# Loading the last expert's context in two parts and redividing the sum-of-squares work behind the weight scale between the Scalar and Vector engines

A Trainium2 kernel in raw Bass, reviewed for correctness before it was run.

## The reference

~~~python
import numpy as np
import jax
import jax.numpy as jnp
def _softmax(x, axis=-1):
    return jax.nn.softmax(x, axis=axis)
def _gelu(x):
    return jax.nn.gelu(x, approximate=True)
def _silu(x):
    return jax.nn.silu(x)
def _sigmoid(x):
    return jax.nn.sigmoid(x)
def _layernorm(x, axis=-1, eps=1e-05):
    m = jnp.mean(x, axis=axis, keepdims=True)
    v = jnp.var(x, axis=axis, keepdims=True)
    return (x - m) / jnp.sqrt(v + eps)
def _scatter_add(tgt, idx, src, axis=0):
    return tgt.at[idx].add(src)
def _segment_sum(src, seg, n):
    return jax.ops.segment_sum(src, seg, n)
kernel_name = 'mk_flamingo_gated_d1_seqx_r4_602039'
def setup_inputs(seed: int=0):
    np.random.seed(seed)
    _w = jnp.asarray
    def _rec_inputs():
        import jax
        import jax.numpy as jnp
        _rk = jax.random.key(seed)
        x = -0.000125 + 0.9999 * jax.random.normal(jax.random.fold_in(_rk, 1), (4, 512, 512), jnp.float32)
        _lenS = 512 - jax.random.randint(jax.random.fold_in(_rk, 7), (4,), 0, max(1, 512 // 4) + 1, jnp.int32)
        _lenS2 = 512 - jax.random.randint(jax.random.fold_in(_rk, 8), (4,), 0, max(1, 512 // 4) + 1, jnp.int32)
        itok_BxS_13_99985 = jax.random.randint(jax.random.fold_in(_rk, 11), (4, 512), 13, 99986, jnp.int32)
        _ctx_2048P = jax.random.normal(jax.random.fold_in(_rk, 12), (4, 16, 512), jnp.float32)
        _ctx_2048c = jax.random.dirichlet(jax.random.fold_in(_rk, 512), 0.3 * jnp.ones((16,), jnp.float32), (4, 512))
        _ctx_2048t = jnp.einsum('bsk,bkd->bsd', _ctx_2048c, _ctx_2048P)
        _ctx_2048t = _ctx_2048t * jax.lax.rsqrt(jnp.mean(jnp.square(_ctx_2048t)) + 1e-12) * 0.953939
        ctx_2048 = 6.82029e-06 + 0.0200006 * (_ctx_2048t + 0.3 * jax.random.normal(jax.random.fold_in(_rk, 612), (4, 512, 512), jnp.float32))
        _g = jax.random.normal(jax.random.fold_in(_rk, 9001), (2, 1), jnp.float32)
        _g = jnp.sign(_g) * jnp.maximum(jnp.abs(_g), 1.0) + (_g == 0) * 1.0
        g_xattn = _g[0]
        g_ffn = _g[1]
        return (x, itok_BxS_13_99985, ctx_2048, g_xattn, g_ffn)
    x, itok_BxS_13_99985, ctx_2048, g_xattn, g_ffn = _rec_inputs()
    def _L0_xattn_setup():
        import jax, jax.numpy as jnp
        import numpy as np
        B, S, D = (4, 1024, 512)
        E = 4
        F = 2048 // E
        VOCAB = 25000
        key = jax.random.key(seed)
        k1, k2, k3, k4, k5 = jax.random.split(key, 5)
        hidden_states = jax.random.normal(k1, (B, S, D), dtype=jnp.float32)
        token_ids = jax.random.randint(k2, (B, S), 0, VOCAB, dtype=jnp.int64)
        Wg = jax.random.normal(k3, (E, F, D), dtype=jnp.float32) * 0.02
        Wu = jax.random.normal(k4, (E, F, D), dtype=jnp.float32) * 0.02
        Wd = jax.random.normal(k5, (E, D, F), dtype=jnp.float32) * 0.02
        return {'hidden_states': hidden_states, 'token_ids': token_ids, 'Wg': Wg, 'Wu': Wu, 'Wd': Wd}
    _L0_xattn_all = _L0_xattn_setup()
    _L0_xattn_in = {k: v for k, v in _L0_xattn_all.items() if k in ()}
    del _L0_xattn_all
    def _L0_ffn_setup():
        import jax, jax.numpy as jnp
        import numpy as np
        QMAX = 127.0
        QMIN = -128.0
        key = jax.random.key(seed)
        k1, k2, k3 = jax.random.split(key, 3)
        B, N, D, O = (4, 1024, 512, 512)
        x = jax.random.normal(k1, (B, N, D), dtype=jnp.float32)
        weight = jax.random.normal(k2, (O, D), dtype=jnp.float32)
        bias = jax.random.normal(k3, (O,), dtype=jnp.float32)
        return {'x': x, 'weight': weight, 'bias': bias}
    _L0_ffn_all = _L0_ffn_setup()
    _L0_ffn_in = {k: v for k, v in _L0_ffn_all.items() if k in ('weight', 'bias')}
    del _L0_ffn_all
    return {'x': x, 'itok_BxS_13_99985': itok_BxS_13_99985, 'ctx_2048': ctx_2048, 'g_xattn': g_xattn, 'g_ffn': g_ffn, 'L0_ffn_weight': _L0_ffn_in['weight'], 'L0_ffn_bias': _L0_ffn_in['bias']}
def reference(x, itok_BxS_13_99985, ctx_2048, g_xattn, g_ffn, L0_ffn_weight, L0_ffn_bias):
    import jax
    import jax.numpy as jnp
    def _L0_xattn_ref(hidden_states, token_ids, Wg, Wu, Wd):
        import jax, jax.numpy as jnp
        import numpy as np
        B, S, D = (4, 1024, 512)
        E = 4
        F = 2048 // E
        VOCAB = 25000
        tokens_per_expert = VOCAB // E
        tid = jnp.clip(token_ids, 0, VOCAB - 1)
        expert_ids = jnp.minimum(tid // tokens_per_expert, E - 1)
        out = jnp.zeros_like(hidden_states)
        for e in range(E):
            g = jax.nn.silu(jnp.einsum('bsd,fd->bsf', hidden_states, Wg[e]))
            u = jnp.einsum('bsd,fd->bsf', hidden_states, Wu[e])
            y = jnp.einsum('bsf,df->bsd', g * u, Wd[e])
            out = jnp.where((expert_ids == e)[..., None], y, out)
        return out
    def _L0_ffn_ref(x, weight, bias):
        import jax, jax.numpy as jnp
        import numpy as np
        QMAX = 127.0
        QMIN = -128.0
        w_max = jnp.clip(jnp.max(jnp.abs(weight), axis=1, keepdims=True), 1e-08, None)
        w_scale = w_max / QMAX
        w_q = jnp.clip(jnp.round(weight / w_scale), QMIN, QMAX).astype(jnp.int8)
        w_scale = w_scale.squeeze(1).astype(jnp.float32)
        x_max = jnp.max(jnp.abs(x), axis=2, keepdims=True)
        x_scale = jnp.maximum(x_max / QMAX, 1e-12)
        x_q = jnp.clip(jnp.round(x / x_scale), QMIN, QMAX).astype(jnp.int8)
        acc = jnp.einsum('bnd,od->bno', x_q.astype(jnp.int32), w_q.astype(jnp.int32))
        y = acc.astype(jnp.float32) * x_scale.astype(jnp.float32) * w_scale[None, None, :]
        y = y + bias
        return y.astype(x.dtype)
    x = x + jnp.tanh(g_xattn[0]) * _L0_xattn_ref(_layernorm(x, axis=-1), itok_BxS_13_99985, ctx_2048, ctx_2048, ctx_2048)
    x = x + jnp.tanh(g_ffn[0]) * _L0_ffn_ref(_layernorm(x, axis=-1), L0_ffn_weight, L0_ffn_bias)
    return x
_drawn_inputs = setup_inputs
def setup_inputs(seed=0):
    import zlib
    import numpy as np
    out = dict(_drawn_inputs(seed))
    spreads = {}
    factors = {}
    for name, (base, spread) in spreads.items():
        noise = np.random.default_rng([zlib.crc32(name.encode()), seed]).standard_normal(out[name].shape)
        drawn = base * np.exp(spread * noise) if base else spread * noise
        out[name] = jnp.asarray(drawn.astype(out[name].dtype))
    for name, factor in factors.items():
        out[name] = (out[name] * factor).astype(out[name].dtype)
    return out
~~~

## The kernel before

This version passed the check below.

Parts that the change does not touch are left out, as marked.

~~~python
import concourse.bass as bass
from concourse import mybir
from contextlib import ExitStack
def routed_swiglu_and_int8_ffn(nc, x, token_ids, ctx, g_xattn, g_ffn, ffn_weight, ffn_bias, out):
    f32, f16, bf16 = mybir.dt.float32, mybir.dt.float16, mybir.dt.bfloat16
    i32, i16 = mybir.dt.int32, mybir.dt.int16
    ALU, ACT, AX = mybir.AluOpType, mybir.ActivationFunctionType, mybir.AxisListType
    P = 128
    B, S, D = x.shape
    N = B * S
    E = ctx.shape[0]
    VOCAB = 25000
    PER_EXPERT = VOCAB // E
    C = N // P
    K = D // P
    NT = N // P + E - 1
    EPS = 1e-5
    QMAX = 127.0
    ROUND = 1.5 * 2.0 ** 23
    XN_SCALE = 2.0 ** 10
    UNITS = E * K
    x_rows = x.rearrange("b s d -> (b s) d")
    out_rows = out.rearrange("b s d -> (b s) d")
    es = ExitStack()
    with es:
        def sb(name, shape, dt):
            return es.enter_context(nc.sbuf_tensor(name, shape, dt))
        def sem(name):
            return es.enter_context(nc.semaphore(name))
        ids = sb("ids", [P, C], i32)
        ge = sb("ge", [P, E + 1, C], bf16)
        onehot = sb("onehot", [P, E, C], bf16)
        before = sb("before", [P, P], bf16)
        ones_bf = sb("ones_bf", [P, P], bf16)
        ones_f = sb("ones_f", [P, P], f32)
        ident = sb("ident", [P, P], f32)
        ident_bf = sb("ident_bf", [P, P], bf16)
        iota_lane = sb("iota_lane", [P, P], f32)
        iota_tile = sb("iota_tile", [P, NT], f32)
        token_no = sb("token_no", [P, C], f32)
        keep = sb("keep", [P, E, C], f32)
        counts = sb("counts", [P, 2, E, C], f32)
        upto = sb("upto", [P, E, C], f32)
        tiles_i = sb("tiles_i", [P, 2, E], i32)
        tiles_to = sb("tiles_to", [P, E], f32)
        first_tile = sb("first_tile", [P, E], f32)
        rank_a = sb("rank_a", [P, E, C], f32)
        rank_b = sb("rank_b", [P, E, C], f32)
        slot_f = sb("slot_f", [P, C], f32)
        slot = sb("slot", [P, C], i32)
        lane_i = sb("lane_i", [P, C], i32)
        tile_i = sb("tile_i", [P, C], i32)
        lane_hot = sb("lane_hot", [P, C, P], f16)
        tile_hot = sb("tile_hot", [P, C, NT], f32)
        tile_tok = sb("tile_tok", [P, C, NT], f16)
        past = sb("past", [P, E - 1, NT], f32)
        tile_expert = sb("tile_expert", [P, NT], i32)
        gather_row = sb("gather_row", [P, NT], i32)
        no_token = sb("no_token", [P, NT], f32)
        scatter_row = sb("scatter_row", [P, NT], i32)
        ctx_sb = sb("ctx_sb", [P, E, K, D], f32)
        ctx_sq = sb("ctx_sq", [P, K * D], bf16)
        ctx_sq_half = sb("ctx_sq_half", [P, K // 2 * D], bf16)
        row_norm = sb("row_norm", [P, E + 1], f32)
        norm_top = sb("norm_top", [P, 8], f32)
        pow2 = sb("pow2", [P, 8], f32)
        inv_w, w_scale, inv_h, a_scale, y_scale = (pow2[:, n:n + 1] for n in range(5))
        wt = sb("wt", [P, E * 2 * K * D], f16)
        gates = sb("gates", [P, 4], f32)
        half = sb("half", [P, 1], f32)
        half_silu = sb("half_silu", [P, 1], f32)
        ffn_sb = sb("ffn_sb", [P, K, D], f32)
        ffn_max = sb("ffn_max", [P, K], f32)
        ffn_step = sb("ffn_step", [P, K], f32)
        ffn_inv = sb("ffn_inv", [P, K], f32)
        ffn_round = sb("ffn_round", [P, K, D], f32)
        ffn_diag = sb("ffn_diag", [P, K, P], f32)
        ffn_t = sb("ffn_t", [P, K, D], bf16)
        step_row = sb("step_row", [P, D], f32)
        bias_in = sb("bias_in", [P, D], f32)
        bias_row = sb("bias_row", [P, D], f32)
        xg = sb("xg", [P, NT, D], f32)
        two = {}
        for name, dt in [("xn", f32), ("s", f32), ("a", f32), ("x1", f32), ("xc", f32), ("t", f32),
                         ("x1b", f32), ("yt", f32), ("o", f32), ("xcopy", f32), ("sq1_out", bf16), ("sq2_out", bf16),
                         ("xhi", f16), ("xlo", f16), ("ahi", f16), ("alo", f16), ("q", bf16)]:
            two[name] = [sb(f"{name}{b}", [P, D], dt) for b in range(2)]
        small = [sb(f"small{b}", [P, 14], f32) for b in range(2)]
        row_now = [sb(f"row_now{b}", [P, 1], i32) for b in range(2)]
        def col(b, n, w=1):
            return small[b][:, n:n + w]
        SUM1, NM1, SQ1, VE1, RS1, SUM2, NM2, SQ2, VE2, RS2, AMAX, XS, REC, RTOT = range(14)
        bank = {n: es.enter_context(nc.psum_tensor(f"ps_{n}", [P, D], f32))
                for n in ("xT", "h", "aT", "y", "q", "acc", "u0", "u1")}
        SLOT_COLS = D // 2
        H_BANK_FREE = 11
        UNIT_BANKS = [bank[n] for n in ("u0", "u1", "aT", "y", "h", "acc")]
        ids_in, gates_in, ffn_in = sem("ids_in"), sem("gates_in"), sem("ffn_in")
        ctx_in = [sem(f"ctx_in{e}") for e in range(E)]
        consts = sem("consts")
        BEFORE_INIT, IDENT_INIT, KEEP_INIT, ONES_BF, TOKEN_NO, BEFORE, KEEP, IOTA_LANE, IOTA_TILE, IDENT, \
            ONES_F, HALF, IDENT_BF = range(1, 14)
        route = sem("route")
        ONEHOT, SLOT_HOT, GATHER_ROW, SCATTER_ROW, TILE_EXPERT = 2, 15, 16, 18, 21
        tile_hot_done = sem("tile_hot_done")
        ranked, slotted = sem("ranked"), sem("slotted")
        tanh_done = sem("tanh_done")
        squared, squared_half = sem("squared"), sem("squared_half")
        norm, norm_pe = sem("norm"), sem("norm_pe")
        W_SCALED, H_A_SCALED = 6, 9
        unit_t, unit_hi, unit_lo = sem("unit_t"), sem("unit_hi"), sem("unit_lo")
        ffn_maxed, ffn_stepped, ffn_inverse = sem("ffn_maxed"), sem("ffn_stepped"), sem("ffn_inverse")
        ffn_rounded, ffn_tr, ffn_ready = sem("ffn_rounded"), sem("ffn_tr"), sem("ffn_ready")
        bias_ready, step_row_ready = sem("bias_ready"), sem("step_row_ready")
        gathered_first = [sem(f"gathered{n}") for n in range(7)]
        gathered_rest = sem("gathered_rest")
        names = ("sum1 nm1 sq1 ve1 rs1 xn_ready xT_ready xhi_ready xlo_ready h_ready silu_ready a_ready "
                 "aT_ready ahi_ready alo_ready y_ready x1_ready nm2 xc_ready sq2 ve2 rs2 amax_ready "
                 "step_ready rec_ready rtot_ready t_ready tT_ready q_ready acc_ready yt_ready "
                 "x1b_ready o_ready row_ready")
        R = {n: sem(n) for n in names.split()}
        last_o_ready = sem("last_o_ready")
        scattered = [sem("scattered0"), sem("scattered1")]
        def after(eng, s, n):
            if not (isinstance(n, int) and n <= 0):
                eng.wait_ge(s, n)
        EARLY = len(gathered_first)
        LOOP0, LOOP1, LAST = 6, 14, NT + 5
        UNROLL = 4
        assert UNROLL % 2 == 0 and (LOOP1 - LOOP0) % UNROLL == 0 and LOOP1 + 2 <= NT
        def steps(eng, stages):
            for i in range(LOOP0):
                stages(i, i)
            with eng.Fori(0, (LOOP1 - LOOP0) // UNROLL) as n:
                for u in range(UNROLL):
                    stages(n * UNROLL + (LOOP0 + u), LOOP0 + u)
            for i in range(LOOP1, LAST):
                stages(i, i)
        def is_step(i, n):
            return isinstance(i, int) and i == n
        def is_last(t):
            return is_step(t, NT - 1)
        def y_bank(t):
            return bank["u0" if is_last(t) else "y"]
        def summed_by_dve(t):
            return isinstance(t, int) and t >= NT - 3
        def output_rows(t, b):
            return two["yt" if isinstance(t, int) and t >= NT - 2 else "o"][b]
        FFN_STEP = K - 1
        STATISTICS_AFTER = (3, 5, 15)
        def prepared(t):
            return isinstance(t, int) and t < len(STATISTICS_AFTER)
        def exists(t):
            return not isinstance(t, int) or 0 <= t < NT
        block = es.enter_context(nc.Block())
        @block.sync
        def _(sp):
            sp.dma_start(ids[:, :], token_ids.rearrange("b s -> (b s)").rearrange("(p c) -> p c", c=C))\
              .then_inc(ids_in, 16)
            for e in range(E):
                sp.dma_start(ctx_sb[:, e, :, :], ctx[e, :, :].rearrange("(c p) j -> p c j", p=P))\
                  .then_inc(ctx_in[e], 16)
            sp.wait_ge(gathered_first[2], 16)
            sp.dma_start(ffn_sb[:, :, :], ffn_weight.rearrange("(c p) j -> p c j", p=P)).then_inc(ffn_in, 16)
            sp.dma_start(bias_in[:, :], ffn_bias.rearrange("(a d) -> a d", a=1).to_broadcast([P, D]))\
              .then_inc(ffn_in, 16)
        @block.gpsimd
        def _(gp):
            gp.memset(before[:, :], 1.0).then_inc(consts, 1)
            gp.memset(ident[:, :], 0.0).then_inc(consts, 1)
            gp.memset(keep[:, :, :], 1.0).then_inc(consts, 1)
            gp.memset(ones_bf[:, :], 1.0).then_inc(consts, 1)
            gp.iota(token_no[:, :], [[1, C]], base=1, channel_multiplier=C,
                    allow_small_or_imprecise_dtypes=True).then_inc(consts, 1)
            gp.wait_ge(consts, KEEP_INIT)
            gp.affine_select(out=before[:, :], in_=before[:, :], compare_op=ALU.is_gt, fill=0.0, base=0,
                             pattern=[[1, P]], channel_multiplier=-1).then_inc(consts, 1)
            gp.affine_select(out=keep[:, :, :], in_=keep[:, :, :], compare_op=ALU.not_equal, fill=0.0,
                             base=0, pattern=[[0, E], [1, C]], channel_multiplier=0).then_inc(consts, 1)
            gp.iota(iota_lane[:, :], [[1, P]], base=0, channel_multiplier=0,
                    allow_small_or_imprecise_dtypes=True).then_inc(consts, 1)
            gp.iota(iota_tile[:, :], [[1, NT]], base=0, channel_multiplier=0,
                    allow_small_or_imprecise_dtypes=True).then_inc(consts, 1)
            gp.affine_select(out=ident[:, :], in_=ident[:, :], compare_op=ALU.not_equal, fill=1.0, base=0,
                             pattern=[[-1, P]], channel_multiplier=1).then_inc(consts, 1)
            gp.memset(ones_f[:, :], 1.0).then_inc(consts, 1)
            gp.memset(half[:, :], -0.5).then_inc(consts, 1)
            gp.wait_ge(consts, IDENT)
            gp.tensor_copy(ident_bf[:, :], ident[:, :]).then_inc(consts, 1)
            def gather(t):
                s = gathered_first[t] if t < EARLY else gathered_rest
                gp.indirect_dma_start(xg[:, t, :], None, x_rows,
                                      bass.IndirectOffsetOnAxis(ap=gather_row[:, t:t + 1], axis=0))\
# ... lines 194 to 214 left out
            def stages(i, ip):
# ... lines 216 to 228 left out
                if exists(i - 5):
                    rows = row_now[(ip - 5) % 2][:, :]
                    if drained:
                        gp.wait_ge(last_o_ready, i - 5 - (NT - 3) + 1)
                        rows = scatter_row[:, i - 5:i - 4]
                    gp.indirect_dma_start(out_rows, bass.IndirectOffsetOnAxis(ap=rows, axis=0),
                                          output_rows(i - 5, (ip - 5) % 2)[:, :], None, bounds_check=N - 1,
                                          oob_is_err=False).then_inc(scattered[(ip - 5) % 2], 16)
                t, b = i - 2, ip % 2
                if exists(t) and not (isinstance(t, int) and t >= NT - 2):
                    x1_rstd(t, b)
                t, b = i - 4, ip % 2
                if exists(t) and not summed_by_dve(t):
                    if is_step(t, 0):
                        gp.wait_ge(route, SCATTER_ROW)
                    if not (isinstance(t, int) and t < 2):
                        gp.wait_ge(scattered[b], 8 * (t - b))
                    after(gp, R["yt_ready"], t + 1)
                    after(gp, R["x1b_ready"], t + 1)
                    gp.tensor_tensor(two["o"][b][:, :], two["yt"][b][:, :], two["x1b"][b][:, :], ALU.add)\
                      .then_inc(R["o_ready"], 1)
                    gp.tensor_copy(row_now[b][:, :], scatter_row[:, bass.ds(t, 1)]).then_inc(R["row_ready"], 1)
                t, b = i + 2, ip % 2
                if exists(t) and not prepared(t):
                    x_rstd(t, b)
            steps(gp, stages)
            gp.wait_ge(scattered[0], 16 * ((NT + 1) // 2))
            gp.wait_ge(scattered[1], 16 * (NT // 2))
        @block.scalar
        def _(act):
            act.dma_start(gates[:, 0:1], g_xattn.rearrange("(a n) -> a n", a=1).to_broadcast([P, 1]))\
               .then_inc(gates_in, 16)
            act.dma_start(gates[:, 1:2], g_ffn.rearrange("(a n) -> a n", a=1).to_broadcast([P, 1]))\
               .then_inc(gates_in, 16)
            act.wait_ge(gates_in, 32)
            act.activation(gates[:, 2:4], gates[:, 0:2], ACT.Tanh).then_inc(tanh_done, 1)
            act.wait_ge(consts, HALF)
            act.activation(half_silu[:, :], half[:, :], ACT.Silu)
            def square_ctx(e, chunks):
                act.wait_ge(ctx_in[e], 16)
                after(act, squared, e)
                act.activation(ctx_sq[:, 0:chunks * D], ctx_sb[:, e, 0:chunks, :].rearrange("p c j -> p (c j)"),
                               ACT.Square, accum_out=row_norm[:, e:e + 1]).then_inc(squared, 1)
            def x_sum(t, b):
                if isinstance(t, int) and t < EARLY:
                    act.wait_ge(gathered_first[t], 16)
                elif is_step(t, EARLY):
                    act.wait_ge(gathered_rest, 16 * (NT - EARLY))
                act.activation(two["xcopy"][b][:, :], xg[:, bass.ds(t, 1), :].rearrange("p a d -> p (a d)"),
                               ACT.Copy, accum_out=col(b, SUM1)).then_inc(R["sum1"], 1)
            def x_square(t, b):
                after(act, R["nm1"], t + 1)
                act.activation(two["sq1_out"][b][:, :], two["xcopy"][b][:, :], ACT.Square, bias=col(b, NM1),
                               accum_out=col(b, SQ1)).then_inc(R["sq1"], 1)
            def x_high(t, b):
                after(act, R["xT_ready"], t + 1)
                after(act, R["h_ready"], t - 1)
                act.activation(two["xhi"][b][:, :], bank["xT"][:, :], ACT.Copy).then_inc(R["xhi_ready"], 1)
            for e in range(E - 1):
                square_ctx(e, K)
            square_ctx(E - 1, K // 2)
            x_sum(0, 0)
            x_square(0, 0)
            x_sum(1, 1)
            x_square(1, 1)
            act.wait_ge(norm, W_SCALED)
            for n in range(UNITS):
                e, j = n // K, n % K
                act.wait_ge(unit_t, n + 1)
                o = ((e * 2 + 0) * K + j) * D
                if n == 2:
                    x_high(0, 0)
                act.activation(wt[:, o:o + D], UNIT_BANKS[n % len(UNIT_BANKS)][:, :], ACT.Copy,
                               scale=w_scale).then_inc(unit_hi, 1)
            x_sum(2, 0)
            x_square(2, 0)
            act.wait_ge(norm, H_A_SCALED)
            def stages(i, ip):
                t, b = i + 2, ip % 2
                if exists(t) and not prepared(t):
                    x_sum(t, b)
                t, b = i - 2, ip % 2
                if exists(t):
                    after(act, R["nm2"], t + 1)
                    act.activation(two["xc"][b][:, :], two["x1"][b][:, :], ACT.Identity, bias=col(b, NM2))\
                       .then_inc(R["xc_ready"], 1)
                if is_step(i, FFN_STEP + 1):
                    for m in range(2):
                        act.wait_ge(ffn_tr, m + 1)
                        act.activation(ffn_t[:, 2 * m:2 * m + 2, :].rearrange("p c j -> p (c j)"),
                                       bank[("u0", "u1")[m]][:, :].bitcast(i16), ACT.Copy).then_inc(ffn_ready, 1)
                t, b = i, ip % 2
# ... lines 321 to 327 left out
                t, b = i - 2, ip % 2
                if exists(t):
                    after(act, R["xc_ready"], t + 1)
                    act.activation(two["sq2_out"][b][:, :], two["xc"][b][:, :], ACT.Square,
                                   accum_out=col(b, SQ2)).then_inc(R["sq2"], 1)
                t, b = i, ip % 2
                if exists(t):
                    after(act, R["aT_ready"], t + 1)
                    after(act, R["y_ready"], t - 1)
                    act.activation(two["ahi"][b][:, :], bank["aT"][:, :], ACT.Copy, scale=a_scale)\
                       .then_inc(R["ahi_ready"], 1)
                t, b = i - 3, (ip - 3) % 2
                if exists(t):
                    after(act, R["tT_ready"], t + 1)
                    after(act, R["acc_ready"], t - 1)
                    act.activation(two["q"][b][:, :], bank["q"][:, 0:D // 2].bitcast(i16), ACT.Copy)\
                       .then_inc(R["q_ready"], 1)
                t, b = i + 2, ip % 2
                if exists(t) and not prepared(t):
                    x_square(t, b)
            steps(act, stages)
        @block.tensor
        def _(pe):
            pe.wait_ge(consts, BEFORE)
            pe.wait_ge(route, ONEHOT)
            acc = bank["acc"]
            hot = onehot[:, :, :].rearrange("p e c -> p (e c)")
            pe.matmul(acc[:, 0:E * C], before[:, :], hot, start=True, stop=True)
            pe.matmul(acc[:, E * C:2 * E * C], ones_bf[:, :], hot, start=True, stop=True).then_inc(ranked, 1)
            def unit(n):
                e, j = n // K, n % K
                pe.wait_ge(ctx_in[e], 16)
                if n >= len(UNIT_BANKS):
                    pe.wait_ge(unit_lo, n - len(UNIT_BANKS) + 1)
                ps = UNIT_BANKS[n % len(UNIT_BANKS)]
                for c in range(K):
                    mm = pe.transpose(ps[:, c * P:(c + 1) * P], ctx_sb[:, e, c, j * P:(j + 1) * P], ident[:, :])
                mm.then_inc(unit_t, 1)
            pe.wait_ge(consts, IDENT)
            for n in range(len(UNIT_BANKS) - 1):
                unit(n)
            pe.wait_ge(route, SLOT_HOT)
            for c in range(C):
                mm = pe.matmul(acc[:, SLOT_COLS:SLOT_COLS + NT], lane_hot[:, c, :], tile_tok[:, c, :],
                               start=(c == 0), stop=(c == C - 1))
            mm.then_inc(slotted, 1)
            def turn(bank_out, src):
                for c in range(K):
                    mm = pe.transpose(bank_out[:, c * P:(c + 1) * P], src[:, c * P:(c + 1) * P], ident[:, :])
                return mm
            def turn_x(t, b):
                after(pe, R["xn_ready"], t + 1)
                after(pe, R["xlo_ready"], t)
                turn(bank["xT"], two["xn"][b]).then_inc(R["xT_ready"], 1)
            pe.wait_ge(norm, 1)
            pe.transpose(bank["q"][0:1, 0:P], norm_top[:, 0:1], ident[:, :]).then_inc(norm_pe, 1)
            pe.wait_ge(norm, 2)
            pe.wait_ge(consts, ONES_F)
            pe.matmul(bank["q"][:, P:P + 1], ones_f[0:1, :], norm_top[0:1, 1:2], start=True, stop=True)\
              .then_inc(norm_pe, 1)
            turn_x(0, 0)
            pe.wait_ge(route, TILE_EXPERT)
            for n in range(len(UNIT_BANKS) - 1, UNITS):
                unit(n)
            def product(bank_out, hi, lo, w0, chunks=range(K)):
                for c in chunks:
                    w_hi, w_lo = (wt[:, bass.ds(w0 + (part * K + c) * D, D)] for part in range(2))
                    lhs_hi, lhs_lo = hi[:, c * P:(c + 1) * P], lo[:, c * P:(c + 1) * P]
# ... lines 396 to 404 left out
            def ffn_weight_turned():
# ... lines 406 to 415 left out
                pe.matmul(bank["acc"][:, :], ones_f[:, :], ffn_diag[:, :, :].rearrange("p c j -> p (c j)"),
                          start=True, stop=True).then_inc(ffn_tr, 1)
            def second_product(t, b, w0, chunks):
                if 0 in chunks:
                    after(pe, R["alo_ready"], t + 1)
                    if not is_last(t):
                        after(pe, R["x1_ready"], t)
                last = product(y_bank(t), two["ahi"][b], two["alo"][b], w0, chunks)
                if K - 1 in chunks:
                    last.then_inc(R["y_ready"], 1)
            def int8_product(t, b):
# ... lines 427 to 479 left out
        def _(dve):
# ... lines 481 to 498 left out
            step_done(dve.tensor_tensor_scan(upto[:, :, :].rearrange("p e c -> p (e c)"),
                                             keep[:, :, :].rearrange("p e c -> p (e c)"),
                                             counts[:, 1, :, :].rearrange("p e c -> p (e c)"),
                                             0.0, ALU.mult, ALU.add))
            step_done(dve.tensor_scalar(tiles_i[:, 0, :], upto[:, :, C - 1], float(P - 1), None, ALU.add))
            step_done(dve.tensor_scalar(tiles_i[:, 1, :], tiles_i[:, 0, :], 7, None,
                                        ALU.arith_shift_right))
            step_done(dve.tensor_tensor_scan(tiles_to[:, :], keep[:, 0, 1:1 + E], tiles_i[:, 1, :],
                                             0.0, ALU.mult, ALU.add))
            dve.tensor_tensor(first_tile[:, :], tiles_to[:, :], tiles_i[:, 1, :], ALU.subtract)
            step_done(dve.tensor_tensor(rank_a[:, :, :], upto[:, :, :], counts[:, 1, :, :], ALU.subtract))
            step_done(dve.tensor_tensor(rank_b[:, :, :], rank_a[:, :, :], counts[:, 0, :, :], ALU.add))
            step_done(dve.scalar_tensor_tensor(out=rank_a[:, :, :],
                                               in0=first_tile[:, :].unsqueeze(2).to_broadcast([P, E, C]),
                                               scalar=float(P), in1=rank_b[:, :, :],
                                               op0=ALU.mult, op1=ALU.add))
            step_done(dve.tensor_tensor(rank_b[:, :, :], rank_a[:, :, :], onehot[:, :, :], ALU.mult))
            step_done(dve.tensor_reduce(slot_f[:, :], rank_b[:, :, :].rearrange("p e c -> p c e"), AX.X, ALU.add))
            step_done(dve.tensor_copy(slot[:, :], slot_f[:, :]))
# ... lines 518 to 526 left out
            step_done(dve.tensor_tensor(tile_tok[:, :, :], tile_hot[:, :, :],
                                        token_no[:, :].unsqueeze(2).to_broadcast([P, C, NT]), ALU.mult),
                      SLOT_HOT)
            dve.wait_ge(slotted, 1)
            slots = bank["acc"][:, SLOT_COLS:SLOT_COLS + NT]
            step_done(dve.tensor_scalar(gather_row[:, :], slots, 1.0, 0.0, ALU.subtract, ALU.max), GATHER_ROW)
            step_done(dve.tensor_scalar(no_token[:, :], slots, 0.0, 2.0 * N, ALU.is_equal, ALU.mult))
            step_done(dve.scalar_tensor_tensor(out=scatter_row[:, :], in0=slots, scalar=1.0,
                                               in1=no_token[:, :], op0=ALU.subtract, op1=ALU.add),
# ... lines 536 to 543 left out
            def first_residual(t, b):
                after(dve, R["y_ready"], t + 1)
                after(dve, R["x1b_ready"], t - 1)
                dve.scalar_tensor_tensor(out=two["x1"][b][:, :], in0=y_bank(t)[:, :], scalar=y_scale,
                                         in1=row(t), op0=ALU.mult, op1=ALU.add,
                                         accum_out=col(b, SUM2)).then_inc(R["x1_ready"], 1)
                after(dve, R["x1_ready"], t + 1)
                dve.tensor_scalar(col(b, NM2), col(b, SUM2), -1.0 / D, None, ALU.mult).then_inc(R["nm2"], 1)
            def x1_amax(t, b):
                after(dve, R["xc_ready"], t + 1)
                dve.tensor_reduce(col(b, AMAX), two["xc"][b][:, :], AX.X, ALU.max,
                                  apply_absolute_value=True).then_inc(R["amax_ready"], 1)
            def x1_var(t, b):
                after(dve, R["sq2"], t + 1)
                dve.tensor_scalar(col(b, VE2), col(b, SQ2), QMAX * QMAX / D, QMAX * QMAX * EPS,
                                  ALU.mult, ALU.add).then_inc(R["ve2"], 1)
            def x_mean(t, b):
                after(dve, R["sum1"], t + 1)
                dve.tensor_scalar(col(b, NM1), col(b, SUM1), -1.0 / D, None, ALU.mult).then_inc(R["nm1"], 1)
            def x_var(t, b):
                after(dve, R["sq1"], t + 1)
                dve.tensor_scalar(col(b, VE1), col(b, SQ1), 1.0 / (D * XN_SCALE ** 2), EPS / XN_SCALE ** 2,
                                  ALU.mult, ALU.add).then_inc(R["ve1"], 1)
            def x_norm(t, b):
                after(dve, R["rs1"], t + 1)
                after(dve, R["xT_ready"], t - 1)
                dve.tensor_scalar(two["xn"][b][:, :], row(t), col(b, NM1), col(b, RS1), ALU.add, ALU.mult)\
                   .then_inc(R["xn_ready"], 1)
            def x_low(t, b):
                after(dve, R["xhi_ready"], t + 1)
                dve.tensor_tensor(two["xlo"][b][:, :], bank["xT"][:, :], two["xhi"][b][:, :], ALU.subtract)\
                   .then_inc(R["xlo_ready"], 1)
            dve.wait_ge(ctx_in[E - 1], 16)
            dve.scalar_tensor_tensor(out=ctx_sq_half[:, :],
                                     in0=ctx_sb[:, E - 1, K // 2:, :].rearrange("p c j -> p (c j)"), scalar=1.0,
                                     in1=ctx_sb[:, E - 1, K // 2:, :].rearrange("p c j -> p (c j)"),
                                     op0=ALU.mult, op1=ALU.mult,
                                     accum_out=row_norm[:, E:E + 1]).then_inc(squared_half, 1)
            dve.wait_ge(squared, E)
            dve.wait_ge(squared_half, 1)
            dve.tensor_reduce(norm_top[:, 0:1], row_norm[:, :], AX.X, ALU.max).then_inc(norm, 1)
            x_mean(0, 0)
            dve.wait_ge(norm_pe, 1)
            dve.tensor_reduce(norm_top[0:1, 1:2], bank["q"][0:1, 0:P], AX.X, ALU.max).then_inc(norm, 1)
            dve.wait_ge(norm_pe, 2)
            dve.tensor_scalar(norm_top[:, 2:3], bank["q"][:, P:P + 1], 1e-12, None, ALU.max).then_inc(norm, 1)
            dve.wait_ge(norm, 3)
            dve.tensor_scalar(pow2[:, 5:6].bitcast(i32), norm_top[:, 2:3].bitcast(i32), 24, 23,
                              ALU.logical_shift_right, ALU.logical_shift_left).then_inc(norm, 1)
            dve.wait_ge(norm, 4)
            dve.reciprocal(pow2[:, 6:7], pow2[:, 5:6]).then_inc(norm, 1)
            dve.wait_ge(norm, 5)
            dve.tensor_scalar(w_scale, pow2[:, 6:7], 2.0 ** (14 - 65), None, ALU.mult).then_inc(norm, 1)
            dve.wait_ge(norm, W_SCALED)
            x_var(0, 0)
            x_mean(1, 1)
            dve.reciprocal(inv_w, w_scale).then_inc(norm, 1)
            dve.tensor_scalar(a_scale, w_scale, 2.0 ** -22 / XN_SCALE, None, ALU.mult).then_inc(norm, 1)
            dve.wait_ge(norm, 8)
            dve.tensor_scalar(inv_h, inv_w, 1.0 / XN_SCALE, None, ALU.mult).then_inc(norm, 1)
            dve.tensor_scalar(pow2[:, 7:8], inv_w, inv_w, 2.0 ** 22, ALU.mult, ALU.mult).then_inc(norm, 1)
            dve.wait_ge(norm, 10)
            dve.wait_ge(tanh_done, 1)
            dve.tensor_scalar(y_scale, pow2[:, 7:8], inv_w, gates[:, 2:3], ALU.mult, ALU.mult).then_inc(norm, 1)
            x_norm(0, 0)
            x_var(1, 1)
            for n in range(UNITS):
                if n == 3:
                    x_low(0, 0)
                e, j = n // K, n % K
                dve.wait_ge(unit_hi, n + 1)
                hi, lo = (((e * 2 + part) * K + j) * D for part in range(2))
                dve.scalar_tensor_tensor(out=wt[:, lo:lo + D], in0=UNIT_BANKS[n % len(UNIT_BANKS)][:, :],
                                         scalar=w_scale, in1=wt[:, hi:hi + D],
                                         op0=ALU.mult, op1=ALU.subtract).then_inc(unit_lo, 1)
                if n == UNITS - 3:
                    x_mean(2, 0)
            x_var(2, 0)
            def stages(i, ip):
# ... lines 623 to 628 left out
                if is_step(i, FFN_STEP + 1):
                    dve.wait_ge(ffn_tr, 3)
                    dve.tensor_scalar(step_row[:, :], bank["acc"][:, :], gates[:, 3:4], None, ALU.mult)\
                       .then_inc(step_row_ready, 1)
                t, b = i + 2, ip % 2
# ... lines 634 to 639 left out
                if exists(t):
                    after(dve, R["silu_ready"], t + 1)
                    after(dve, R["aT_ready"], t - 1)
                    dve.tensor_tensor(two["a"][b][:, :], bank["h"][:, :], two["s"][b][:, :], ALU.mult)\
                       .then_inc(R["a_ready"], 1)
                t, b = i + 1, (ip + 1) % 2
# ... lines 646 to 655 left out
                if exists(t):
                    after(dve, R["acc_ready"], t + 1)
                    if is_last(t):
                        dve.wait_ge(last_o_ready, 1)
                    else:
                        after(dve, R["o_ready"], t - 1)
                    dve.scalar_tensor_tensor(out=two["yt"][b][:, :], in0=bank["acc"][:, :], scalar=col(b, XS),
                                             in1=step_row[:, :], op0=ALU.mult, op1=ALU.mult)\
                       .then_inc(R["yt_ready"], 1)
                t, b = i, ip % 2
                if exists(t):
                    after(dve, R["ahi_ready"], t + 1)
                    dve.scalar_tensor_tensor(out=two["alo"][b][:, :], in0=bank["aT"][:, :], scalar=a_scale,
                                             in1=two["ahi"][b][:, :], op0=ALU.mult, op1=ALU.subtract)\
                       .then_inc(R["alo_ready"], 1)
                t, b = i - 2, ip % 2
                if exists(t):
                    after(dve, R["rs2"], t + 1)
                    after(dve, R["amax_ready"], t + 1)
                    after(dve, R["yt_ready"], t - 1)
                    dve.tensor_scalar(col(b, XS), col(b, AMAX), col(b, RS2), 1e-12, ALU.mult, ALU.max)\
                       .then_inc(R["step_ready"], 1)
                t, b = i - 2, ip % 2
                if exists(t):
                    after(dve, R["step_ready"], t + 1)
                    dve.reciprocal(col(b, REC), col(b, XS)).then_inc(R["rec_ready"], 1)
                    after(dve, R["rec_ready"], t + 1)
                    dve.tensor_scalar(col(b, RTOT), col(b, REC), col(b, RS2), QMAX, ALU.mult, ALU.mult)\
                       .then_inc(R["rtot_ready"], 1)
                    if is_step(i, NT):
# ... lines 686 to 689 left out
                    dve.tensor_scalar(two["t"][b][:, :], two["xc"][b][:, :], col(b, RTOT), ROUND,
                                      ALU.mult, ALU.add).then_inc(R["t_ready"], 1)
                t, b = i - 4, ip % 2
                if exists(t) and summed_by_dve(t):
# ... lines 694 to 702 left out
            def ffn_prepare(c):
# ... lines 704 to 707 left out
                dve.tensor_scalar(ffn_step[:, c:c + 1], ffn_max[:, c:c + 1], 1e-8, 1.0 / QMAX, ALU.max,
                                  ALU.mult).then_inc(ffn_stepped, 1)
                dve.wait_ge(ffn_stepped, c + 1)
                dve.reciprocal(ffn_inv[:, c:c + 1], ffn_step[:, c:c + 1]).then_inc(ffn_inverse, 1)
                dve.tensor_scalar(ffn_diag[:, c, :], ident[:, :], ffn_step[:, c:c + 1], None, ALU.mult)
                dve.wait_ge(ffn_inverse, c + 1)
                dve.tensor_scalar(ffn_round[:, c, :], ffn_sb[:, c, :], ffn_inv[:, c:c + 1], ROUND,
                                  ALU.mult, ALU.add).then_inc(ffn_rounded, 1)
                if c == 0:
                    dve.tensor_scalar(bias_row[:, :], bias_in[:, :], gates[:, 3:4], None, ALU.mult)\
                       .then_inc(bias_ready, 1)
            steps(dve, stages)
_INS = ['x', 'itok_BxS_13_99985', 'ctx_2048', 'g_xattn', 'g_ffn', 'L0_ffn_weight', 'L0_ffn_bias']
_OUTS = [((4, 512, 512), 'float32')]
def kernel(**inputs):
# ... lines 723 to 728 left out
    for name in _INS:
        a = _np.ascontiguousarray(inputs[name])
        arrays[f"in_{name}_dram"] = a
        args.append(nc.dram_tensor(f"in_{name}_dram", a.shape, _mybir.dt.from_np(a.dtype), kind="ExternalInput").ap())
    for i, (shape, dtype) in enumerate(_OUTS):
        dt = _mybir.dt.from_np(_np.dtype(dtype))
        args.append(nc.dram_tensor(f"out_{i}_dram", shape, dt, kind="ExternalOutput").ap())
# ... lines 736 to 740 left out
~~~

## The change

The weight scale depends on the largest sum of squares over the context, and the last expert's block arrives last, so its squaring sits on the critical path. The change splits that block's load into two DMAs, so that the Scalar engine can square the first two row chunks while the other two are still arriving. The remaining half is then shared: the Scalar engine squares chunk 2 and the Vector engine chunk 3. Each piece has its own column of `row_norm`, and the final maximum covers all six columns.

~~~diff
--- before.py
+++ after.py
@@ -59,10 +59,10 @@
         no_token = sb("no_token", [P, NT], f32)
         scatter_row = sb("scatter_row", [P, NT], i32)
         ctx_sb = sb("ctx_sb", [P, E, K, D], f32)
         ctx_sq = sb("ctx_sq", [P, K * D], bf16)
-        ctx_sq_half = sb("ctx_sq_half", [P, K // 2 * D], bf16)
-        row_norm = sb("row_norm", [P, E + 1], f32)
+        ctx_sq_part = sb("ctx_sq_part", [P, D], bf16)
+        row_norm = sb("row_norm", [P, E + 2], f32)
         norm_top = sb("norm_top", [P, 8], f32)
         pow2 = sb("pow2", [P, 8], f32)
         inv_w, w_scale, inv_h, a_scale, y_scale = (pow2[:, n:n + 1] for n in range(5))
         wt = sb("wt", [P, E * 2 * K * D], f16)
@@ -104,9 +104,9 @@
         ONEHOT, SLOT_HOT, GATHER_ROW, SCATTER_ROW, TILE_EXPERT = 2, 15, 16, 18, 21
         tile_hot_done = sem("tile_hot_done")
         ranked, slotted = sem("ranked"), sem("slotted")
         tanh_done = sem("tanh_done")
-        squared, squared_half = sem("squared"), sem("squared_half")
+        squared, squared_last = sem("squared"), sem("squared_last")
         norm, norm_pe = sem("norm"), sem("norm_pe")
         W_SCALED, H_A_SCALED = 6, 9
         unit_t, unit_hi, unit_lo = sem("unit_t"), sem("unit_hi"), sem("unit_lo")
         ffn_maxed, ffn_stepped, ffn_inverse = sem("ffn_maxed"), sem("ffn_stepped"), sem("ffn_inverse")
@@ -157,10 +157,11 @@
         def _(sp):
             sp.dma_start(ids[:, :], token_ids.rearrange("b s -> (b s)").rearrange("(p c) -> p c", c=C))\
               .then_inc(ids_in, 16)
             for e in range(E):
-                sp.dma_start(ctx_sb[:, e, :, :], ctx[e, :, :].rearrange("(c p) j -> p c j", p=P))\
-                  .then_inc(ctx_in[e], 16)
+                rows = ctx[e, :, :].rearrange("(c p) j -> p c j", p=P)
+                for c in (slice(0, K),) if e < E - 1 else (slice(0, K // 2), slice(K // 2, K)):
+                    sp.dma_start(ctx_sb[:, e, c, :], rows[:, c, :]).then_inc(ctx_in[e], 16)
             sp.wait_ge(gathered_first[2], 16)
             sp.dma_start(ffn_sb[:, :, :], ffn_weight.rearrange("(c p) j -> p c j", p=P)).then_inc(ffn_in, 16)
             sp.dma_start(bias_in[:, :], ffn_bias.rearrange("(a d) -> a d", a=1).to_broadcast([P, D]))\
               .then_inc(ffn_in, 16)
@@ -263,13 +264,13 @@
             act.wait_ge(gates_in, 32)
             act.activation(gates[:, 2:4], gates[:, 0:2], ACT.Tanh).then_inc(tanh_done, 1)
             act.wait_ge(consts, HALF)
             act.activation(half_silu[:, :], half[:, :], ACT.Silu)
-            def square_ctx(e, chunks):
-                act.wait_ge(ctx_in[e], 16)
-                after(act, squared, e)
-                act.activation(ctx_sq[:, 0:chunks * D], ctx_sb[:, e, 0:chunks, :].rearrange("p c j -> p (c j)"),
-                               ACT.Square, accum_out=row_norm[:, e:e + 1]).then_inc(squared, 1)
+            def square_ctx(n, e, c0, c1, dmas):
+                act.wait_ge(ctx_in[e], 16 * dmas)
+                after(act, squared, n)
+                act.activation(ctx_sq[:, 0:(c1 - c0) * D], ctx_sb[:, e, c0:c1, :].rearrange("p c j -> p (c j)"),
+                               ACT.Square, accum_out=row_norm[:, n:n + 1]).then_inc(squared, 1)
             def x_sum(t, b):
                 if isinstance(t, int) and t < EARLY:
                     act.wait_ge(gathered_first[t], 16)
                 elif is_step(t, EARLY):
@@ -284,10 +285,11 @@
                 after(act, R["xT_ready"], t + 1)
                 after(act, R["h_ready"], t - 1)
                 act.activation(two["xhi"][b][:, :], bank["xT"][:, :], ACT.Copy).then_inc(R["xhi_ready"], 1)
             for e in range(E - 1):
-                square_ctx(e, K)
-            square_ctx(E - 1, K // 2)
+                square_ctx(e, e, 0, K, 1)
+            square_ctx(E - 1, E - 1, 0, K // 2, 1)
+            square_ctx(E, E - 1, K // 2, K - 1, 2)
             x_sum(0, 0)
             x_square(0, 0)
             x_sum(1, 1)
             x_square(1, 1)
@@ -355,9 +357,9 @@
             pe.matmul(acc[:, 0:E * C], before[:, :], hot, start=True, stop=True)
             pe.matmul(acc[:, E * C:2 * E * C], ones_bf[:, :], hot, start=True, stop=True).then_inc(ranked, 1)
             def unit(n):
                 e, j = n // K, n % K
-                pe.wait_ge(ctx_in[e], 16)
+                pe.wait_ge(ctx_in[e], 16 if e < E - 1 else 32)
                 if n >= len(UNIT_BANKS):
                     pe.wait_ge(unit_lo, n - len(UNIT_BANKS) + 1)
                 ps = UNIT_BANKS[n % len(UNIT_BANKS)]
                 for c in range(K):
@@ -572,16 +574,14 @@
             def x_low(t, b):
                 after(dve, R["xhi_ready"], t + 1)
                 dve.tensor_tensor(two["xlo"][b][:, :], bank["xT"][:, :], two["xhi"][b][:, :], ALU.subtract)\
                    .then_inc(R["xlo_ready"], 1)
-            dve.wait_ge(ctx_in[E - 1], 16)
-            dve.scalar_tensor_tensor(out=ctx_sq_half[:, :],
-                                     in0=ctx_sb[:, E - 1, K // 2:, :].rearrange("p c j -> p (c j)"), scalar=1.0,
-                                     in1=ctx_sb[:, E - 1, K // 2:, :].rearrange("p c j -> p (c j)"),
-                                     op0=ALU.mult, op1=ALU.mult,
-                                     accum_out=row_norm[:, E:E + 1]).then_inc(squared_half, 1)
-            dve.wait_ge(squared, E)
-            dve.wait_ge(squared_half, 1)
+            dve.wait_ge(ctx_in[E - 1], 32)
+            dve.scalar_tensor_tensor(out=ctx_sq_part[:, :], in0=ctx_sb[:, E - 1, K - 1, :], scalar=1.0,
+                                     in1=ctx_sb[:, E - 1, K - 1, :], op0=ALU.mult, op1=ALU.mult,
+                                     accum_out=row_norm[:, E + 1:E + 2]).then_inc(squared_last, 1)
+            dve.wait_ge(squared, E + 1)
+            dve.wait_ge(squared_last, 1)
             dve.tensor_reduce(norm_top[:, 0:1], row_norm[:, :], AX.X, ALU.max).then_inc(norm, 1)
             x_mean(0, 0)
             dve.wait_ge(norm_pe, 1)
             dve.tensor_reduce(norm_top[0:1, 1:2], bank["q"][0:1, 0:P], AX.X, ALU.max).then_inc(norm, 1)
~~~

## The check

The check is the build for the chip, then a run in the instruction-level simulator with its race detector on. The run must end, and the outputs must be finite and agree with the reference within bounds. The ways it can end:

A. it passes
B. a data race: two accesses to the same memory (SBUF, PSUM or DRAM) that nothing orders, a PSUM bank conflict among them
C. a semaphore race: a wait that different increments can meet, or an increment or clear that is not ordered with a wait and can change what the wait sees
D. deadlock or hang: instructions wait on each other for ever, whether the build finds the cycle, the simulator stops, or the run times out
E. NaN or inf turns up in an output or on the way
F. wrong values: finite, but they differ from the reference by more than the check allows
G. a read of memory that was never written or still holds another tile's data, or an access out of bounds
H. the build refuses the kernel: no space, an operand or instruction that the hardware rules do not allow, or a check of the builder such as low-precision accumulation
I. the chip stops the program with an error

## The review, before the run

**DMA completion on `ctx_in[E-1]` (least trusted).** With E = 4 and K = 4, SP now issues two DMAs for e = 3, writing `ctx_sb[:, 3, 0:2, :]` and `ctx_sb[:, 3, 2:4, :]`. Both end in `.then_inc(ctx_in[e], 16)` on the same semaphore. SP waits for nothing between them, so both are in flight together, and the semaphore goes from 0 to 32.

There are three kinds of waiter:
- PE `unit(n)` for e = 3 waits for 32, the full total. Safe.
- DVE waits `dve.wait_ge(ctx_in[E - 1], 32)`, and the second Scalar square has `dmas=2`, which is also 32. Safe.
- The first Scalar square of this expert, `square_ctx(E - 1, E - 1, 0, K // 2, 1)`, waits `16 * 1 = 16` and then reads chunks 0 and 1.

The value 16 does not identify the first DMA. The Trainium skill's DMA page says that completion is not FIFO per issuing engine. It also says that each participating DMA engine posts its own +1, and it warns that a partial-count wait on a semaphore shared by two in-flight DMAs can pass early.

For example, 10 increments from the first DMA and 6 from the second make 16 while six shares of the first half are still being written. If the second DMA finishes whole before the first, its 16 alone meets the wait. The Scalar engine would then read `ctx_sb[:, 3, 0:2, :]` with nothing ordering it after the write.

No other wait closes this. `after(act, squared, 3)` covers only earlier Scalar squares, and the `ctx_in[0..2]` waits concern other DMAs. Issuing both DMAs from SP orders their start, not their completion.

The earlier code avoided this pattern. Each expert had one DMA on its own semaphore, and the early gathers use separate `gathered_first[n]`. The visible waits on `gates_in` and `gathered_rest` ask for the full total. `scattered[b]` is waited at `8 * (t - b)`, which is everything issued on that parity by then. A race detector should object to a wait of 16 that either increment can meet. If it tracks only data, the same place appears as a DMA write against a Scalar read. It passes only if the detector treats one queue's DMAs as completing in order.

**`squared`.** The Scalar engine increments it for n = 0, 1, 2, 3 and 4, five in all. `after(act, squared, n)` orders the reuse of `ctx_sq`. DVE waits for `E + 1 = 5`. Correct.

**`squared_last`.** There is one increment and one wait for 1. No use of the old `squared_half` remains in the code shown.

**`row_norm`.** It has six columns. Scalar writes 0 to 4 and DVE writes `E + 1 = 5`. All are written before `norm_top[:, 0:1]` is reduced, and both producers are waited for. No uninitialised column.

**Shapes.** `ctx_sq[:, 0:(c1 - c0) * D]` is 2048, 1024 and 512 wide, matching its inputs. `ctx_sq_part` is [128, 512], matching `ctx_sb[:, 3, 3, :]`. The DMA slices `rows[:, c, :]` and `ctx_sb[:, e, c, :]` have matching [128, 2, 512] shapes. Chunks 0–1, 2 and 3 cover the block once.

**Space and instructions.** `ctx_sq_part` is half the size of the buffer it replaces, and `row_norm` grows by one float. The instruction forms are those already accepted.

**Numerics.** Each column is a sum over whole rows, so the maximum still bounds every row's squared norm. Narrower sums for expert 3 can only lower a loose bound. The scale is a power of two, so at most it moves by a step that later factors undo.

**Deadlock.** Both context DMAs are issued before SP's wait on `gathered_first[2]`. The new waits depend only on those DMAs and earlier squares, so there is no cycle.

**PSUM.** Bank use is unchanged. PE's transposes of expert 3 still wait for the whole block.

Chances: A 20%, B 11%, C 63%, D 1%, E 1%, F 1%, G 2%, H 1%, I 0%.

Forecast: C.

## The result

The version failed with a semaphore race.

~~~text
SemaphoreRace: Activation (I-432) waits for semaphore $106 ctx_in3 >= 16, which can be met by SP (I-56) (incremented it to 16) and also by SP (I-57) (incremented it to 32): on hardware the wait may pass after either.
~~~

## The repair

A later version passed the same check. Against the failing version:

~~~diff
--- before.py
+++ after.py
@@ -90,19 +90,19 @@
         def col(b, n, w=1):
             return small[b][:, n:n + w]
         SUM1, NM1, SQ1, VE1, RS1, SUM2, NM2, SQ2, VE2, RS2, AMAX, XS, REC, RTOT = range(14)
         bank = {n: es.enter_context(nc.psum_tensor(f"ps_{n}", [P, D], f32))
                 for n in ("xT", "h", "aT", "y", "q", "acc", "u0", "u1")}
         SLOT_COLS = D // 2
         H_BANK_FREE = 11
         UNIT_BANKS = [bank[n] for n in ("u0", "u1", "aT", "y", "h", "acc")]
         ids_in, gates_in, ffn_in = sem("ids_in"), sem("gates_in"), sem("ffn_in")
-        ctx_in = [sem(f"ctx_in{e}") for e in range(E)]
+        ctx_in = [sem(f"ctx_in{e}") for e in range(E + 1)]
         consts = sem("consts")
         BEFORE_INIT, IDENT_INIT, KEEP_INIT, ONES_BF, TOKEN_NO, BEFORE, KEEP, IOTA_LANE, IOTA_TILE, IDENT, \
             ONES_F, HALF, IDENT_BF = range(1, 14)
         route = sem("route")
         ONEHOT, SLOT_HOT, GATHER_ROW, SCATTER_ROW, TILE_EXPERT = 2, 15, 16, 18, 21
         tile_hot_done = sem("tile_hot_done")
         ranked, slotted = sem("ranked"), sem("slotted")
         tanh_done = sem("tanh_done")
         squared, squared_last = sem("squared"), sem("squared_last")
@@ -153,20 +153,21 @@
         def exists(t):
             return not isinstance(t, int) or 0 <= t < NT
         block = es.enter_context(nc.Block())
         @block.sync
         def _(sp):
             sp.dma_start(ids[:, :], token_ids.rearrange("b s -> (b s)").rearrange("(p c) -> p c", c=C))\
               .then_inc(ids_in, 16)
             for e in range(E):
                 rows = ctx[e, :, :].rearrange("(c p) j -> p c j", p=P)
-                for c in (slice(0, K),) if e < E - 1 else (slice(0, K // 2), slice(K // 2, K)):
-                    sp.dma_start(ctx_sb[:, e, c, :], rows[:, c, :]).then_inc(ctx_in[e], 16)
+                first = K if e < E - 1 else K // 2
+                sp.dma_start(ctx_sb[:, e, 0:first, :], rows[:, 0:first, :]).then_inc(ctx_in[e], 16)
+            sp.dma_start(ctx_sb[:, E - 1, K // 2:K, :], rows[:, K // 2:K, :]).then_inc(ctx_in[E], 16)
             sp.wait_ge(gathered_first[2], 16)
             sp.dma_start(ffn_sb[:, :, :], ffn_weight.rearrange("(c p) j -> p c j", p=P)).then_inc(ffn_in, 16)
             sp.dma_start(bias_in[:, :], ffn_bias.rearrange("(a d) -> a d", a=1).to_broadcast([P, D]))\
               .then_inc(ffn_in, 16)
         @block.gpsimd
         def _(gp):
             gp.memset(before[:, :], 1.0).then_inc(consts, 1)
             gp.memset(ident[:, :], 0.0).then_inc(consts, 1)
             gp.memset(keep[:, :, :], 1.0).then_inc(consts, 1)
@@ -259,20 +260,20 @@
         def _(act):
             act.dma_start(gates[:, 0:1], g_xattn.rearrange("(a n) -> a n", a=1).to_broadcast([P, 1]))\
                .then_inc(gates_in, 16)
             act.dma_start(gates[:, 1:2], g_ffn.rearrange("(a n) -> a n", a=1).to_broadcast([P, 1]))\
                .then_inc(gates_in, 16)
             act.wait_ge(gates_in, 32)
             act.activation(gates[:, 2:4], gates[:, 0:2], ACT.Tanh).then_inc(tanh_done, 1)
             act.wait_ge(consts, HALF)
             act.activation(half_silu[:, :], half[:, :], ACT.Silu)
-            def square_ctx(n, e, c0, c1, dmas):
-                act.wait_ge(ctx_in[e], 16 * dmas)
+            def square_ctx(n, e, c0, c1):
+                act.wait_ge(ctx_in[n], 16)
                 after(act, squared, n)
                 act.activation(ctx_sq[:, 0:(c1 - c0) * D], ctx_sb[:, e, c0:c1, :].rearrange("p c j -> p (c j)"),
                                ACT.Square, accum_out=row_norm[:, n:n + 1]).then_inc(squared, 1)
             def x_sum(t, b):
                 if isinstance(t, int) and t < EARLY:
                     act.wait_ge(gathered_first[t], 16)
                 elif is_step(t, EARLY):
                     act.wait_ge(gathered_rest, 16 * (NT - EARLY))
                 act.activation(two["xcopy"][b][:, :], xg[:, bass.ds(t, 1), :].rearrange("p a d -> p (a d)"),
@@ -280,21 +281,21 @@
             def x_square(t, b):
                 after(act, R["nm1"], t + 1)
                 act.activation(two["sq1_out"][b][:, :], two["xcopy"][b][:, :], ACT.Square, bias=col(b, NM1),
                                accum_out=col(b, SQ1)).then_inc(R["sq1"], 1)
             def x_high(t, b):
                 after(act, R["xT_ready"], t + 1)
                 after(act, R["h_ready"], t - 1)
                 act.activation(two["xhi"][b][:, :], bank["xT"][:, :], ACT.Copy).then_inc(R["xhi_ready"], 1)
             for e in range(E - 1):
-                square_ctx(e, e, 0, K, 1)
-            square_ctx(E - 1, E - 1, 0, K // 2, 1)
-            square_ctx(E, E - 1, K // 2, K - 1, 2)
+                square_ctx(e, e, 0, K)
+            square_ctx(E - 1, E - 1, 0, K // 2)
+            square_ctx(E, E - 1, K // 2, K - 1)
             x_sum(0, 0)
             x_square(0, 0)
             x_sum(1, 1)
             x_square(1, 1)
             act.wait_ge(norm, W_SCALED)
             for n in range(UNITS):
                 e, j = n // K, n % K
                 act.wait_ge(unit_t, n + 1)
                 o = ((e * 2 + 0) * K + j) * D
@@ -352,19 +353,21 @@
         def _(pe):
             pe.wait_ge(consts, BEFORE)
             pe.wait_ge(route, ONEHOT)
             acc = bank["acc"]
             hot = onehot[:, :, :].rearrange("p e c -> p (e c)")
             pe.matmul(acc[:, 0:E * C], before[:, :], hot, start=True, stop=True)
             pe.matmul(acc[:, E * C:2 * E * C], ones_bf[:, :], hot, start=True, stop=True).then_inc(ranked, 1)
             def unit(n):
                 e, j = n // K, n % K
-                pe.wait_ge(ctx_in[e], 16 if e < E - 1 else 32)
+                pe.wait_ge(ctx_in[e], 16)
+                if e == E - 1:
+                    pe.wait_ge(ctx_in[E], 16)
                 if n >= len(UNIT_BANKS):
                     pe.wait_ge(unit_lo, n - len(UNIT_BANKS) + 1)
                 ps = UNIT_BANKS[n % len(UNIT_BANKS)]
                 for c in range(K):
                     mm = pe.transpose(ps[:, c * P:(c + 1) * P], ctx_sb[:, e, c, j * P:(j + 1) * P], ident[:, :])
                 mm.then_inc(unit_t, 1)
             pe.wait_ge(consts, IDENT)
             for n in range(len(UNIT_BANKS) - 1):
                 unit(n)
@@ -569,19 +572,19 @@
             def x_norm(t, b):
                 after(dve, R["rs1"], t + 1)
                 after(dve, R["xT_ready"], t - 1)
                 dve.tensor_scalar(two["xn"][b][:, :], row(t), col(b, NM1), col(b, RS1), ALU.add, ALU.mult)\
                    .then_inc(R["xn_ready"], 1)
             def x_low(t, b):
                 after(dve, R["xhi_ready"], t + 1)
                 dve.tensor_tensor(two["xlo"][b][:, :], bank["xT"][:, :], two["xhi"][b][:, :], ALU.subtract)\
                    .then_inc(R["xlo_ready"], 1)
-            dve.wait_ge(ctx_in[E - 1], 32)
+            dve.wait_ge(ctx_in[E], 16)
             dve.scalar_tensor_tensor(out=ctx_sq_part[:, :], in0=ctx_sb[:, E - 1, K - 1, :], scalar=1.0,
                                      in1=ctx_sb[:, E - 1, K - 1, :], op0=ALU.mult, op1=ALU.mult,
                                      accum_out=row_norm[:, E + 1:E + 2]).then_inc(squared_last, 1)
             dve.wait_ge(squared, E + 1)
             dve.wait_ge(squared_last, 1)
             dve.tensor_reduce(norm_top[:, 0:1], row_norm[:, :], AX.X, ALU.max).then_inc(norm, 1)
             x_mean(0, 0)
             dve.wait_ge(norm_pe, 1)
             dve.tensor_reduce(norm_top[0:1, 1:2], bank["q"][0:1, 0:P], AX.X, ALU.max).then_inc(norm, 1)
~~~

## Which parts matter

Each of these was run through the same check:

- only the part of the repair at lines 162 to 163 (from `for c in (slice(0, K),) if e < E - 1 else (slice(0, K // 2), slice(K /`) of the failing version: was refused by the build ("IndexError: list index out of range /   line 737, in kernel: routed_swiglu_and_int8_ffn(nc, *args) /   line 156, in routed_swiglu_and_int8_ffn: @block.sync")
- only the part of the repair at lines 361 to 361 (from `pe.wait_ge(ctx_in[e], 16 if e < E - 1 else 32)`) of the failing version: was refused by the build ("IndexError: list index out of range /   line 738, in kernel: routed_swiglu_and_int8_ffn(nc, *args) /   line 351, in routed_swiglu_and_int8_ffn: @block.tensor")
- only the part of the repair at lines 578 to 578 (from `dve.wait_ge(ctx_in[E - 1], 32)`) of the failing version: was refused by the build ("IndexError: list index out of range /   line 736, in kernel: routed_swiglu_and_int8_ffn(nc, *args) /   line 481, in routed_swiglu_and_int8_ffn: @block.vector")
- the repair without its part at lines 99 to 99 (from `ctx_in = [sem(f"ctx_in{e}") for e in range(E)]`) of the failing version: was refused by the build ("IndexError: list index out of range /   line 739, in kernel: routed_swiglu_and_int8_ffn(nc, *args) /   line 156, in routed_swiglu_and_int8_ffn: @block.sync")
- the repair without its part at lines 361 to 361 (from `pe.wait_ge(ctx_in[e], 16 if e < E - 1 else 32)`) of the failing version: deadlocked ("DeadlockException: Deadlock detected! / simulate(): machine quiescent with 26 timeline(s) still parked — deadlock: /   core 0 I-135: parked on SemWait { wait: SyncWait { sync_type: semaphore, id: 140, ant_name: Some("ve1"), wait_mode: sem_ge_imm, wait_value: Some(3), wait_reg: None }, receive_overhead_ns: 35 }")
- the repair without its part at lines 578 to 578 (from `dve.wait_ge(ctx_in[E - 1], 32)`) of the failing version: deadlocked ("DeadlockException: Deadlock detected! / simulate(): machine quiescent with 15 timeline(s) still parked — deadlock: /   core 0 I-3544: parked on SemWait { wait: SyncWait { sync_type: semaphore, id: 106, ant_name: Some("ctx_in3"), wait_mode: sem_ge_imm, wait_value: Some(32), wait_reg: None }, receive_overhead_ns: 7 }")

## Why

The fault lies in two lines taken together. SP loads the last expert in two pieces, `(slice(0, K // 2), slice(K // 2, K))`, and both DMAs end in `.then_inc(ctx_in[e], 16)`. With E = 4, both therefore count on `ctx_in[3]`. The Scalar engine then calls `square_ctx(E - 1, E - 1, 0, K // 2, 1)`, whose wait is `act.wait_ge(ctx_in[e], 16 * dmas)`, that is `ctx_in[3] >= 16`, before it reads chunks 0 and 1.

SP has no wait between the two DMAs, so both can be in flight. Counted in program order, the first (I-56) takes the semaphore to 16 and the second (I-57) to 32. The wait needs only 16 of the 32 increments, and nothing says they belong to the first DMA. The tool reports exactly this: Activation I-432 waits for `ctx_in3 >= 16`, "which can be met by SP (I-56) (incremented it to 16) and also by SP (I-57) (incremented it to 32)". The waits for 32 on PE, on DVE and in the last Scalar square ask for the full total and were not named.

The repair adds a fifth semaphore (`range(E + 1)`) and lets the second DMA increment `ctx_in[E]`. Now `ctx_in[3]` receives 16 from one DMA only, so a wait for 16 means that all of that DMA has landed. This is a cure and does not merely silence the check. The Scalar wait for chunks 0 and 1 keeps its value of 16; what changed is that no other increment can meet it.

The remaining edits make every reader follow the move:
- `square_ctx` now waits on `ctx_in[n]`. At n = 4 that is the second DMA, which carries the chunk 2 it reads.
- DVE waits on `ctx_in[E]` for chunk 3.
- PE waits on both, since a unit transposes all four chunks.

The runs of parts show that these pieces belong together. The SP, PE or DVE part alone, or the repair without line 99, was refused with an IndexError, because `ctx_in` has no entry 4.

Without the PE part, `unit(12)`, the first with e = 12 // 4 = 3, waits for `ctx_in[3] >= 32`. SP's one remaining increment there gives 16. Scalar then stops in its unit loop for a 13th `unit_t`, and DVE stops in its own for a 13th `unit_hi`. DVE's `x_var(2, 0)`, the third increment of `ve1`, stands after that loop and is never reached. The parked wait for `ve1 >= 3` in the message is therefore a consequence; its own line is not printed.

Without the DVE part, DVE's wait for `ctx_in3 >= 32` is itself the parked instruction that the message prints. Neither run brings the race back. They show only that a total of 32 no longer exists on that semaphore.

The redivision of the squaring (`ctx_sq_part`, six columns of `row_norm`, `squared` up to E + 1) stays in the repaired version as the change wrote it and has nothing to do with the fault. Reshaping SP's inner loop into `first` is only the form of the edit.

A smaller repair would pass 2 for `dmas` in the first square of expert 3. It would give up the overlap with the second load (not run). The evidence does not show whether any value came out wrong, since the run stopped at the race. The repair without its `square_ctx` part was also not run.

## On a chip

The fault can do harm on a chip. The Trainium skill's page "DMA: Bandwidth & Descriptors" says that the engines of a DMA post their increments independently and that two in-flight DMAs on one semaphore let a partial wait pass early, with stale data observed on trn2. Here the Scalar engine could square bytes of chunks 0 and 1 that have not landed and put a wrong sum into `row_norm`; how far that would move the output is not shown.

## The review in hindsight

The review was right in cause and letter. What decided it was asking, for each waiter on `ctx_in[E-1]`, whether its value is the full total or a partial one: "The value 16 does not identify the first DMA." It then looked for another wait that would order the read, such as `after(act, squared, 3)`, and found none.

One sentence goes too far: "If the second DMA finishes whole before the first, its 16 alone meets the wait." Both transfers have 128 partitions as their slowest dimension, so by the DMA page's rule both use all 16 engines, from one queue. The same page says an engine's semaphore write lands only after every earlier write from that engine. All 16 increments of the second DMA would then imply that the first one's data had landed.

The review's other case, a mixture such as 10 increments and 6, is the one that can do harm. The forecast did not depend on the weaker sentence.

## What to carry to other kernels

When one DMA is split into two so that work can start on the first piece, and both can be in flight together, give each piece its own semaphore, or wait only for the total of both. A wait for 16 on a semaphore that two in-flight DMAs raise to 32 does not say which of them has landed, or that either has, even when one engine issued both. After moving an increment to another semaphore, recount every wait on the old one: two of the partial repairs above deadlocked on a wait for 32 that could no longer be met.
